# A change to a kernel

A Trainium2 kernel in raw Bass. Each change is traced through the code before it is run; then its result is given, and at the end why.

## The inputs

From the reference program:

~~~python
kernel_name = 'mk_sandwich_d1_jaxref_r4_2019e7'
~~~

The reference program's inputs, by name, type and shape:

~~~text
L0_attn_x: float32 [4, 1024, 512]
L0_attn_w_qkv: float32 [1536, 512]
L0_attn_b_qkv: float32 [1536]
L0_attn_w_out: float32 [512, 512]
L0_attn_b_out: float32 [512]
L0_ffn_router_weight: float32 [8, 512]
L0_ffn_gate_up_proj: float32 [8, 704, 512]
L0_ffn_down_proj: float32 [8, 512, 352]
L0_ffn_sh_gate_w: float32 [1408, 512]
L0_ffn_sh_up_w: float32 [1408, 512]
L0_ffn_sh_down_w: float32 [512, 1408]
L0_ffn_shared_gate_w: float32 [1, 512]
~~~

## The kernel

This version passes the check below. Parts that the changes do not touch are left out, as marked.

~~~python
import itertools
import math
from contextlib import ExitStack
import numpy as np
import concourse.bass as bass
from concourse import mybir
ALU = mybir.AluOpType
ACT = mybir.ActivationFunctionType
F32 = mybir.dt.float32
F32R = mybir.dt.float32r
I32 = mybir.dt.int32
AX = mybir.AxisListType
P = 128
D = 512
KT = D // P
HEADS, HD = 16, 32
GH = P // HD
G = HEADS // GH
TOK = 512
NC = TOK // P
NB = 8
SEQ = 1024
NCH = NB * NC
E, I_MOE, I_SH = 8, 352, 1408
NT = I_SH // P
NF = NB * NT
R = E + 1
EPS = 1e-5
RSQRT_GUESS = float(0x5F3759DF)
UNIT = 768
WGU, WDN = 2, 3
RAW = 3
NW = 16
WAS = 4
WAR = 2 * KT
RWW = (KT - 1) * R + P
GT = 256
NG = (2 * NB * TOK + E * (GT - 1)) // GT
SUB = GT // P
NJ = NG * SUB
NZ = NG // 3
ZROWS = NJ * P // NZ
GU = 2 * I_MOE
DT = 3
DROWS = (P, P, I_MOE - 2 * P)
XG = 8
FS = 16
DX = D + 2
NY = 3
BEFORE = 7
INTERLEAVED = 62
PERIOD, FILL_FROM = 44, 60
F_MOE = BEFORE * NT
PLACES = {
# ... lines 55 to 81 left out
    "SM4": (61.47,),
    "CM": (63.97,),
    "RK": (64.43,),
    "C2": (69,),
    "sc": (61.09, 70,),
    "PG": (66.45,),
    "W": (),
    "ws": (),
}
OPENING = {
# ... lines 92 to 108 left out
ARGS = {"Z": (NC, G), "S": (NC, G), "IP": (NC, 2)}
def attention_offsets(a):
    s = []
    for kind, places in PLACES.items():
        if a == 0:
            places = OPENING.get(kind, places)
        shape = ARGS.get(kind, (len(places),) if len(places) > 1 else ())
        for args, at in zip(itertools.product(*(range(n) for n in shape)), places):
            s.append((at, (kind, a, *args)))
    if a == 0:
        for i in range(NZ):
            s.append((20 + 8 * (i // G) + i % G, ("zf", a, i)))
    return s
def ffn_parts(n):
    first = [("GA", n)]
    second = [("UP", n), ("SI", n)]
    third = []
    f, t = divmod(n, NT)
    if n % F_MOE:
        first.insert(0, ("HH", n - 1))
        first.insert(1, ("HL", n - 1))
    if n + 1 < NF:
        first.insert(0, ("SPL", n + 1, 0))
        second.insert(0, ("SPL", n + 1, 1))
        for half in range(2):
            u = 2 * (n + 1) + half + RAW
            if u < 2 * NF:
                (first, second)[half].insert(1, ("raw", u))
    if n % F_MOE:
        third += ffn_down(n - 1)
    if t == 0 and n != F_MOE:
        first.insert(0, ("xti", f))
    return [first, second, third]
def ffn_last(n):
    return [("HH", n), ("HL", n)] + ffn_down(n)
def ffn_down(n):
    f, t = divmod(n, NT)
    out = [("DN", n)]
    if t == NT - 1:
        for c in range(NC):
            out += [("EV", f, c), ("sho", f, c)]
    return out
def moe_step(j):
    g, s = divmod(j, SUB)
    out = []
    live = j < NJ
    def split(kind, n):
        if g + 1 < NG and live:
            out.append((kind, g + 1, n))
    if live:
        out += [("GU", j, 0)]
    if j:
        out += [("HT", j - 1)]
    if s == 0:
        split("WG", 0)
    if live:
        out += [("GU", j, 1)]
        if j + 1 < NJ:
            out += [("XT", j + 1)]
    split("WG" if s == 0 else "WD", 1 if s == 0 else 0)
    if live:
        out += [("GU", j, 2), ("GU", j, 3), ("MS", j)]
    if j:
        out += [("MD", j - 1), ("yo", j - 1)]
        if j - 1 + XG < NJ:
            out += [("xg", j - 1 + XG)]
    for n in ((2, 3) if s == 0 else (1, 2)):
        split("WG" if s == 0 else "WD", n)
    if live:
        if s == 0 and g + 3 < NG:
            out += [("rgu", g + 3)]
        if s == 1 and g + 2 < NG:
            out += [("rdn", g + 2)]
    return out
def final_chunk(q):
    return [("FX", q), ("fo", q)] + ([("fl", q + FS)] if q + FS < NCH else [])
PASSES = {"T1": 2, "QK": 12, "V": 12, "KT": 2, "S": 4, "IP": 6, "ST": 4, "OUT": 12, "T2": 2, "R1": 12, "R2": 2, "RK": 1,
          "GA": 12, "UP": 12, "DN": 12}
def passes(pieces):
    return sum(PASSES.get(p[0], 0) for p in pieces)
def schedule():
    seq = []
    placed = sorted(((PERIOD * a + at, piece) for a in range(NB) for at, piece in attention_offsets(a)),
                    key=lambda x: x[0])
    parts = [p for n in range(INTERLEAVED) for p in ffn_parts(n)]
    total = sum(max(1, passes([p])) for at, p in placed if at >= FILL_FROM) + sum(passes(p) for p in parts)
    given, filled = 0, 0
# ... lines 196 to 212 left out
        parts = ffn_parts(n)
# ... lines 214 to 226 left out
    seq += [("xti", BEFORE)]
    for j in range(NJ + 1):
        seq += moe_step(j)
    for q in range(FS):
        seq += [("fl", q)]
    tiles = NF - F_MOE
    queue = []
    for b in range(BEFORE):
        queue += [[("FA", NC * b + c)] for c in range(NC)]
        queue += [[("FR", b)]]
        queue += [final_chunk(NC * b + c) for c in range(NC)]
    done_ = 0
    span = 3 * tiles - 6
    for i in range(3 * tiles):
        n = F_MOE + i // 3
        for p in ffn_parts(n)[i % 3]:
            if p[0] not in ("EV", "sho"):
                seq += [p]
        upto = min(len(queue), (i + 1) * len(queue) // (NT * 3 - 3))
        for p in queue[done_:upto]:
            seq += p
        done_ = max(done_, upto)
    for p in ffn_last(NF - 1):
        if p[0] == "EV":
            seq += [("FA", NC * p[1] + p[2])]
# ... lines 252 to 257 left out
PIECES = schedule()
PARTS = {"N1A": "V", "N1B": "V", "N1": "A", "W": "AV", "T1": "PAV", "QK": "PA", "V": "PV", "KT": "PV", "Z": "A", "S": "PV",
         "IP": "PAV", "ST": "PV", "OUT": "PV", "LO": "V", "LN": "A", "L": "V", "LX": "A", "T2": "PAV", "R1": "PA", "R2": "PV",
         "SM1": "AV", "SM2": "V", "SM3": "V", "SM4": "V", "CM": "V", "RK": "PV", "PG": "V", "C2": "V",
         "SPL": "AV", "GA": "P", "UP": "P", "SI": "AV", "HH": "A", "HL": "V", "DN": "P", "EV": "A",
         "WG": "AV", "WD": "AV", "GU": "P", "HT": "PAV", "XT": "PAV", "MS": "AV", "MD": "PA",
         "FA": "V", "FR": "V", "FX": "AV",
         "zf": "G", "xin": "S", "xr": "S", "ws": "S", "x1o": "G", "xto": "G", "sc": "G", "sho": "G", "xg": "S", "rgu": "G", "rdn": "G",
         "wa": "S", "raw": "S", "xti": "S", "yo": "G", "fl": "S", "fo": "S"}
ORDER = {e: [p for p in PIECES if e in PARTS[p[0]]] for e in "PAVSG"}
PLACE = {e: {p: i + 1 for i, p in enumerate(ORDER[e])} for e in "PAV"}
BANKED = [p for p in ORDER["P"] if p[0] in
          ("T1", "QK", "V", "KT", "S", "IP", "ST", "OUT", "T2", "R1", "R2", "RK")]
ALONE = sum(p in BANKED for p in ORDER["P"][:ORDER["P"].index(("GA", 0))])
BANK = {p: i % 8 if i < ALONE else 6 + i % 2 for i, p in enumerate(BANKED)}
def bank_before(piece):
    i = BANKED.index(piece)
    return next((p for p in reversed(BANKED[:i]) if BANK[p] == BANK[piece]), None)
def last_alone(bank):
    return next(p for p in reversed(BANKED[:ALONE]) if BANK[p] == bank)
def done(engine, *piece):
    return PLACE[engine][piece]
R_THR = 0
R_LE = R_THR + 16
R_GIDX = R_LE + E * E
R_PCOL = R_GIDX + NG
R_TRI = R_PCOL + 1
R_W = R_TRI + P
def build(nc, x, w_att, w_ffn, w_gu, w_dn, w_router, b_qk, b_v, b_out, t_mask, t_dq, t_dk, t_lam, t_blk, t_ident,
          t_rank, t_newton, t_route, t_ids, out):
    x_d = x.rearrange("(b c p) d -> b c p d", b=NB, c=NC)
    out_d = out.rearrange("(n p) d -> n p d", p=P)
    x1_d = nc.dram_tensor("x1_scratch", [NCH, P, D], F32, kind="Internal").ap()
    xt_d = nc.dram_tensor("xt_scratch", [NB, 2, P, KT * TOK], F32, kind="Internal").ap()
    acc_d = nc.dram_tensor("ffn_out", [NB * TOK + P, D], F32, kind="Internal").ap()
    ws_d = nc.dram_tensor("att_w_split", [NW, 2, P, D], F32, kind="Internal").ap()
    xs_d = nc.dram_tensor("x1_normed_by_expert", [NJ * P, DX], F32, kind="Internal").ap()
    wgu_d = w_gu.rearrange("e p n -> (e p) n")
    wdn_d = w_dn.rearrange("e p n -> (e p) n")
    with ExitStack() as ctx:
        def sb(name, shape, dt=F32, scope=ctx):
            return scope.enter_context(nc.sbuf_tensor(name, [P] + shape, dt))
        def sem(name):
            return ctx.enter_context(nc.semaphore(name))
# ... lines 302 to 307 left out
        cw2 = sb("combine_second", [NC])
        ids = sb("token_id", [NCH + 1], I32)
        sig = sb("shared_gate", [NCH])
        posf = sb("pos", [2, NC])
        posi = sb("pos_int", [NCH, 2], I32)
# ... lines 313 to 315 left out
        raw = sb("ffn_w_raw", [RAW, UNIT])
# ... lines 317 to 321 left out
        def ffn_small(scope, tag):
            hid = sb("hidden" + tag, [TOK], scope=scope)
            return (hid, hid, sb("hidden_hi" + tag, [TOK], F32R, scope=scope),
                    sb("hidden_lo" + tag, [TOK], F32R, scope=scope))
# ... lines 326 to 349 left out
        xn2 = sb("x1_normed", [NC, DX], scope=phase1)
# ... lines 351 to 366 left out
        x1 = sb("x1", [2, D], scope=phase1)
# ... lines 368 to 373 left out
        before = sb("chosen_before", [NC + 1, E], scope=phase1)
# ... lines 375 to 387 left out
        def wa_raw(u):
            i = u % WAR
            if i < KT:
                return raw_flat[:, i * D:(i + 1) * D]
            return (shs if i < KT + 2 else o)[:, i % 2, :]
# ... lines 393 to 408 left out
        phase2.close()
        phase3 = ExitStack()
        small3 = ffn_small(phase3, "_late")
        fsh = sb("fin_shared", [FS, D], scope=phase3)
        fx1 = sb("fin_x1", [FS, D], scope=phase3)
        fst = sb("fin_stats", [NC, 6], scope=phase3)
        fmv = sb("fin_mean_var", [2, NC, 2], scope=phase3)
        fvs = sb("fin_var_scaled", [4, NC], scope=phase3)
        frstd, frtmp = sb("fin_rstd", [2, NC], scope=phase3), sb("fin_rstd_tmp", [NC], scope=phase3)
        fshift = sb("fin_shift", [2, NC], scope=phase3)
        phase3.close()
        ps = ctx.enter_context(nc.psum_tensor("banks", [P, 8, D], F32))
        acc = ps[:, 0:4, :]
# ... lines 422 to 427 left out
        p_piece, a_piece, v_piece = sem("pe_piece"), sem("act_piece"), sem("dve_piece")
# ... lines 429 to 434 left out
        x1_out = [sem(f"x1_out{i}") for i in range(2)]
        xt_out = sem("xT_out")
        xt_in = [sem(f"xT_in{k}") for k in range(KT)]
        xs_zero, acc_zero, unused_id = sem("x1_by_expert_zero"), sem("ffn_out_zero"), sem("unused_row_id")
        xs_out = [sem(f"x1_by_expert_out{i}") for i in range(NC)]
        sh_out = [sem(f"shared_out{i}") for i in range(2)]
        raw_in = [sem(f"raw_in{i}") for i in range(RAW)]
        xg_in = [sem(f"moe_x_in{i}") for i in range(XG)]
        rgu_in = [sem(f"moe_gu_in{i}") for i in range(2)]
        rdn_in = sem("moe_dn_in")
        y_out = sem("moe_y_added")
        fin_in = [sem(f"fin_in{i}") for i in range(FS)]
        out_stored = [sem(f"out_stored{i}") for i in range(FS)]
        N_CONST, N_LATE = 3, 11
        def small(n):
            return small1 if n < F_MOE else small3
        def pool_piece(pool, kind, *args):
            if kind == "zf":
                a, i = args
                pool.wait_ge(p_piece, done("P", "S", a, *divmod(i, G)))
                if i == 0:
                    pool.wait_ge(const_p, 1)
# ... lines 457 to 461 left out
            elif kind == "x1o":
                a, c = args
                pool.wait_ge(v_piece, done("V", "L", a, c // 2))
                pool.dma_start(out=x1_d[NC * a + c], in_=x1[:, c % 2, :]).then_inc(x1_out[c % 2], 16)
            elif kind == "xto":
                a, = args
                pool.wait_ge(v_piece, done("V", "T2", a, NC - 1))
                pool.dma_start(out=xt_d[a, 0], in_=xs_hi[:, :, :].rearrange("p k t -> p (k t)").bitcast(F32)).then_inc(xt_out, 16)
                pool.dma_start(out=xt_d[a, 1], in_=xs_lo[:, :, :].rearrange("p k t -> p (k t)").bitcast(F32)).then_inc(xt_out, 16)
            elif kind == "sc":
                a, k = args
                pool.wait_ge(v_piece, done("V", "C2", a) if k else max(done("V", "RK", a), done("V", "SM4", a)))
                if (a, k) == (0, 0):
                    pool.wait_ge(xs_zero, 16 * NZ)
                for c in range(NC):
                    pool.indirect_dma_start(
                        out=xs_d[:, :], out_offset=bass.IndirectOffsetOnAxis(ap=posi[:, NC * a + c, k:k + 1], axis=0),
                        in_=xn2[:, c, :], in_offset=None).then_inc(xs_out[c], 16)
            elif kind == "sho":
                f, c = args
                pool.wait_ge(a_piece, done("A", "EV", f, c))
                pool.dma_start(out=acc_d[(NC * f + c) * P:(NC * f + c + 1) * P, :], in_=shs[:, c % 2, :]).then_inc(sh_out[c % 2], 16)
            elif kind == "rgu":
                g, = args
                if g == 0:
                    pool.wait_ge(a_piece, done("A", "SM1", NB - 1))
                    pool.wait_ge(xt_out, 16 * 2 * NB)
                    for i in range(2):
                        pool.wait_ge(x1_out[i], 16 * NCH // 2)
                    pool.wait_ge(v_piece, done("V", "PG", NB - 1))
                if g >= 2:
                    pool.wait_ge(v_piece, done("V", "WG", g - 2, KT - 1))
                pool.indirect_dma_start(
                    out=rgu[:, g % 2, :], out_offset=None, in_=wgu_d[:, :],
                    in_offset=bass.IndirectOffsetOnAxis(ap=widx[:, g:g + 1], axis=0)).then_inc(rgu_in[g % 2], 16)
            elif kind == "rdn":
                g, = args
                if g:
                    pool.wait_ge(v_piece, done("V", "WD", g - 1, DT - 1))
                pool.indirect_dma_start(
                    out=rdn[:, :], out_offset=None, in_=wdn_d[:, :],
                    in_offset=bass.IndirectOffsetOnAxis(ap=widx[:, g:g + 1], axis=0)).then_inc(rdn_in, 16)
            elif kind == "yo":
                j, = args
                pool.wait_ge(a_piece, done("A", "MD", j))
                if j:
                    pool.wait_ge(y_out, 16 * j)
                else:
                    pool.wait_ge(acc_zero, 16)
                    for i in range(2):
                        pool.wait_ge(sh_out[i], 16 * BEFORE * NC // 2)
                pool.indirect_dma_start(
                    out=acc_d[:, :], out_offset=bass.IndirectOffsetOnAxis(ap=xg[:, j % XG, D + 1:DX].bitcast(I32), axis=0),
                    in_=y[:, j % NY, :], in_offset=None, compute_op=ALU.add).then_inc(y_out, 16)
        def last_use(a, u):
            if u < 0:
                a, u = a - 1, u + NW
            return ("QK", a, u) if u < 8 else ("V" if u < 12 else "OUT", a, NC - 1)
        def w_landed(a, u):
            return 32 * ((a - 1) * (NW // WAS) + u // WAS + 1)
        def sp_piece(sp, kind, *args):
# ... lines 523 to 527 left out
            elif kind == "xr":
                a, c = args
                n = a * (NC // 2) + c // 2
                if n:
                    sp.wait_ge(x1_out[c % 2], 16 * n)
                    sp.wait_ge(a_piece, done("A", "LX", *divmod(n - 1, 2)))
                sp.dma_start(out=x1[:, c % 2, :], in_=x_d[a, c]).then_inc(xr_in[c % 2], 16)
            elif kind == "wa":
                a, u = args
# ... lines 537 to 552 left out
            elif kind == "raw":
# ... lines 554 to 556 left out
                else:
                    sp.wait_ge(v_piece, done("V", "SPL", *divmod(u - RAW, 2)))
                sp.dma_start(out=raw[:, u % RAW, :], in_=w_ffn[u // 2 % NT, u % 2]).then_inc(raw_in[u % RAW], 16)
            elif kind == "xti":
                f, = args
                sp.wait_ge(xt_out, 16 * 2 * (f + 1))
                if f:
                    sp.wait_ge(p_piece, done("P", "UP", f * NT - 1))
                for k in range(KT):
                    for i, dst in ((0, xt_hi), (1, xt_lo)):
                        sp.dma_start(out=dst[:, k, :].bitcast(F32),
                                     in_=xt_d[f, i][:, k * TOK:(k + 1) * TOK]).then_inc(xt_in[k], 16)
            elif kind == "xg":
                j, = args
                if j >= XG:
                    sp.wait_ge(y_out, 16 * (j - XG + 1))
                if j == 0:
                    sp.wait_ge(a_piece, done("A", "SM1", NB - 1))
                    sp.wait_ge(xt_out, 32 * NB)
                    for c in range(NC):
                        sp.wait_ge(xs_out[c], 32 * NB)
                sp.dma_start(out=xg[:, j % XG, :], in_=xs_d[j * P:(j + 1) * P, :]).then_inc(xg_in[j % XG], 16)
            elif kind == "fl":
                q, = args
                if q == 0:
                    sp.wait_ge(p_piece, done("P", "MD", NJ - 1))
                    sp.wait_ge(y_out, 16 * NJ)
                if q >= FS:
                    sp.wait_ge(out_stored[q % FS], 16 * (q // FS))
                sp.dma_start(out=fsh[:, q % FS, :], in_=acc_d[q * P:(q + 1) * P, :]).then_inc(fin_in[q % FS], 16)
                sp.dma_start(out=fx1[:, q % FS, :], in_=x1_d[q]).then_inc(fin_in[q % FS], 16)
            elif kind == "fo":
                q, = args
                sp.wait_ge(v_piece, done("V", "FX", q))
                sp.dma_start(out=out_d[q], in_=fx1[:, q % FS, :]).then_inc(out_stored[q % FS], 16)
        def fin_in_count(q):
            return 32 * (q // FS + 1)
        def three(pe, out_ap, l_hi, l_lo, r_hi, r_lo, start, stop):
            pe.matmul(out_ap, l_hi, r_hi, start=start, stop=False)
            pe.matmul(out_ap, l_hi, r_lo, start=False, stop=False)
            return pe.matmul(out_ap, l_lo, r_hi, start=False, stop=stop)
        def bank_of(piece):
            return ps[:, BANK[piece], :]
        def pe_evicted(pe, old):
            if "A" in PARTS[old[0]]:
                pe.wait_ge(a_piece, done("A", *old))
            if "V" in PARTS[old[0]]:
                pe.wait_ge(v_piece, done("V", *old))
        def pe_bank(pe, piece):
            old = bank_before(piece)
            if old:
                pe_evicted(pe, old)
            return bank_of(piece)
        def pe_attention(pe, piece):
# ... lines 611 to 653 left out
            elif kind == "IP":
                c, half = args
                pe.wait_ge(v_piece, max(done("V", "S", a, c, 2 * half + 1), done("V", "V", a, c), done("V", "KT", a, c)))
                for gl in range(2):
                    g = 2 * half + gl
# ... lines 659 to 693 left out
            elif kind == "RK":
                pe.wait_ge(v_piece, done("V", "CM", a))
                pe.matmul(b[:, 0:(NC + 1) * E], ones[:, :], before[:, :, :].rearrange("p c e -> p (c e)"),
                          start=True, stop=False)
# ... lines 698 to 700 left out
        def pe_ffn(pe, kind, n):
            f, t = divmod(n, NT)
            if kind in ("GA", "UP"):
# ... lines 704 to 709 left out
                if n == F_MOE:
                    pe.wait_ge(v_piece, done("V", "MS", NJ - 1))
                part = kind == "UP"
                dst = up_ps if part else gate_ps
# ... lines 714 to 721 left out
            else:
                h_hi, h_lo = small(n)[2:]
                pe.wait_ge(v_piece, done("V", "HL", n))
                if n == F_MOE:
                    pe.wait_ge(a_piece, done("A", "MD", NJ - 1))
                for c in range(NC):
                    cs = slice(c * P, (c + 1) * P)
# ... lines 729 to 735 left out
        def pe_moe(pe, kind, j, *args):
            g = j // SUB
            if kind == "GU":
                k, = args
                pe.wait_ge(v_piece, done("V", "WG", g, k))
                if k == 0:
                    pe.wait_ge(v_piece, done("V", "XT", j))
                    if j == 0:
                        pe.wait_ge(v_piece, done("V", "SI", F_MOE - 1))
                    elif j == 1:
                        pe.wait_ge(a_piece, done("A", "EV", BEFORE - 1, 1))
                    else:
                        pe.wait_ge(v_piece, done("V", "MS", j - 2))
# ... lines 749 to 768 left out
            elif kind == "MD":
                pe.wait_ge(v_piece, done("V", "HT", j))
                pe.wait_ge(v_piece, done("V", "WD", g, DT - 1))
                if j < 2:
                    pe.wait_ge(a_piece, done("A", "EV", BEFORE - 1, 2 + j))
                else:
                    pe.wait_ge(a_piece, done("A", "MD", j - 2))
# ... lines 776 to 779 left out
        def chunked(b):
            return b.rearrange("p (k t) -> p k t", t=P)
        def act_attention(act, piece):
# ... lines 783 to 804 left out
            elif kind == "LX":
# ... lines 806 to 810 left out
                for i in range(2):
                    if a:
                        act.wait_ge(xs_out[2 * h + i], 32 * a)
                    op = act.activation(xn2[:, 2 * h + i, 0:D], x1[:, i, :], ACT.Identity, bias=lshift[:, i:i + 1],
                                        scale=lrstd[:, i:i + 1])
# ... lines 816 to 829 left out
            elif kind == "Z":
# ... lines 831 to 833 left out
                if 4 * c + g >= 2:
                    act.wait_ge(p_piece, done("P", "S", a, *divmod(4 * c + g - 2, G)))
                for j in range(GH):
                    r = slice(j * HD, (j + 1) * HD)
# ... lines 838 to 847 left out
            elif kind == "SM1":
                act.wait_ge(v_piece, done("V", "SM1", a))
                act.activation(sm["z"][:, :, :], lg[:, :, E:R], ACT.Exp, scale=-1.0)
                op = act.activation(sm["e"][:, :, :], sm["d"][:, :, :], ACT.Exp)
            op.then_inc(a_piece, 1)
        def act_ffn(act, kind, n, *args):
# ... lines 854 to 867 left out
            elif kind == "SI":
                act.wait_ge(p_piece, done("P", "GA", n))
                if n:
                    act.wait_ge(v_piece, done("V", "HL", n - 1))
                if n == F_MOE:
                    act.wait_ge(y_out, 16 * NJ)
                op = act.activation(sg[:, :], gate_ps, ACT.Silu)
            elif kind == "HH":
                act.wait_ge(v_piece, done("V", "SI", n))
# ... lines 877 to 880 left out
        def act_evict(act, f, c):
            q = NC * f + c
            act.wait_ge(p_piece, done("P", "DN", f * NT + NT - 1))
            if q >= 2:
                act.wait_ge(sh_out[c % 2], 16 * (q // 2))
            act.wait_ge(v_piece, done("V", "SM4", f))
            act.activation(shs[:, c % 2, :], acc[:, c, :], ACT.Copy, scale=sig[:, q:q + 1]).then_inc(a_piece, 1)
        def act_moe(act, kind, i, *args):
            if kind == "WG":
# ... lines 890 to 915 left out
            elif kind == "MD":
                act.wait_ge(p_piece, done("P", "MD", i))
                if i >= NY:
                    act.wait_ge(y_out, 16 * (i - NY + 1))
                op = act.activation(y[:, i % NY, :], mout[i % 2], ACT.Copy, scale=xg[:, i % XG, D:D + 1])
            op.then_inc(a_piece, 1)
        def act_final(act, q):
            b, c = divmod(q, NC)
            act.wait_ge(fin_in[q % FS], fin_in_count(q))
            act.wait_ge(v_piece, done("V", "FR", b))
            act.activation(fx1[:, q % FS, :], fx1[:, q % FS, :], ACT.Identity,
                           bias=fshift[:, b % 2, c:c + 1]).then_inc(a_piece, 1)
        steps = [0]
        def chain(ve, op):
            steps[0] += 1
            op.then_inc(v_step, 1)
            ve.wait_ge(v_step, steps[0])
        def rsqrt(ve, var, n, vs, y_, t):
            chain(ve, ve.scalar_tensor_tensor(out=vs, in0=var.unsqueeze(1).to_broadcast([P, 4, n]), scalar=EPS,
                                              in1=newton[:, :].unsqueeze(2).to_broadcast([P, 4, n]), op0=ALU.add,
                                              op1=ALU.mult))
            chain(ve, ve.tensor_scalar(y_.bitcast(I32), vs[:, 0, :].bitcast(I32), -0.5, RSQRT_GUESS, ALU.mult,
                                       ALU.add))
            for i in range(3):
                if n == 1:
                    chain(ve, ve.scalar_tensor_tensor(out=t, in0=y_, scalar=vs[:, i + 1, 0:1], in1=y_,
                                                      op0=ALU.mult, op1=ALU.mult))
                else:
                    chain(ve, ve.tensor_tensor(t, y_, y_, ALU.mult))
                    chain(ve, ve.tensor_tensor(t, t, vs[:, i + 1, :], ALU.mult))
                chain(ve, ve.scalar_tensor_tensor(out=y_, in0=t, scalar=3.0, in1=y_, op0=ALU.add, op1=ALU.mult))
        def normalisers(ve, mean_var, n, vs, y_, t, shift):
            rsqrt(ve, mean_var[:, :, 1], n, vs, y_, t)
            return ve.scalar_tensor_tensor(out=shift, in0=mean_var[:, :, 0], scalar=-1.0, in1=y_, op0=ALU.mult,
                                           op1=ALU.mult)
        def pair_stats(ve, src):
            for i in range(2):
                op = ve.bn_stats(pst[:, i, :], src[:, i, :])
            chain(ve, op)
            for i in range(2):
                op = ve.bn_aggr(pmv[:, i, :], pst[:, i, :])
            chain(ve, op)
        def wide(t):
            return t.to_broadcast([P, NC, E])
        def first_of_largest(ve, src, largest, onehot):
            chain(ve, ve.tensor_reduce(sm[largest][:, :, :], sm[src][:, :, :], AX.X, ALU.max))
            chain(ve, ve.tensor_tensor(sm["oh"][:, :, :], sm[src][:, :, :], wide(sm[largest][:, :, :]), ALU.is_equal))
            chain(ve, ve.tensor_tensor(sm["key"][:, :, :], sm["oh"][:, :, :],
                                       rank[:, :].unsqueeze(1).to_broadcast([P, NC, E]), ALU.mult))
            chain(ve, ve.tensor_reduce(sm["km"][:, :, :], sm["key"][:, :, :], AX.X, ALU.max))
            return ve.tensor_tensor(onehot, sm["key"][:, :, :], wide(sm["km"][:, :, :]), ALU.is_equal)
        def dve_attention(ve, piece):
# ... lines 968 to 1029 left out
            elif kind == "L":
# ... lines 1031 to 1038 left out
                if n:
                    ve.wait_ge(a_piece, done("A", "LX", *divmod(n - 1, 2)))
                op = normalisers(ve, pmv, 2, pvs[:, :, :], lrstd[:, :], prtmp[:, :], lshift[:, :])
            elif kind == "R2":
# ... lines 1043 to 1048 left out
            elif kind == "SM2":
                ve.wait_ge(a_piece, done("A", "SM1", a))
                chain(ve, ve.tensor_reduce(sm["sum"][:, :, :], sm["e"][:, :, :], AX.X, ALU.add))
                chain(ve, ve.reciprocal(sm["rcp"][:, :, :], sm["sum"][:, :, :]))
                chain(ve, ve.tensor_tensor(sm["p"][:, :, :], sm["e"][:, :, :], wide(sm["rcp"][:, :, :]), ALU.mult))
                op = first_of_largest(ve, "p", "m1", oh[0][:, blk4, :])
            elif kind == "SM3":
                ve.wait_ge(v_piece, done("V", "SM2", a))
                chain(ve, ve.scalar_tensor_tensor(out=sm["d"][:, :, :], in0=oh[0][:, blk4, :], scalar=-4.0,
                                                  in1=sm["p"][:, :, :], op0=ALU.mult, op1=ALU.add))
                op = first_of_largest(ve, "d", "m2", oh[1][:, blk4, :])
            elif kind == "SM4":
                ve.wait_ge(v_piece, done("V", "SM3", a))
                chain(ve, ve.tensor_tensor(sm["s"][:, :, :], sm["m1"][:, :, :], sm["m2"][:, :, :], ALU.add))
                chain(ve, ve.reciprocal(sm["rs"][:, :, :], sm["s"][:, :, :]))
                ve.tensor_copy(xn2[:, :, D + 1].bitcast(I32), ids[:, blk4])
                ve.tensor_tensor(xn2[:, :, D], sm["m1"][:, :, 0], sm["rs"][:, :, 0], ALU.mult)
                chain(ve, ve.tensor_tensor(cw2[:, :], sm["m2"][:, :, 0], sm["rs"][:, :, 0], ALU.mult))
                chain(ve, ve.tensor_scalar(sm["s"][:, :, :], sm["z"][:, :, :], 1.0, None, ALU.add))
                op = ve.reciprocal(sig[:, blk4], sm["s"][:, :, 0])
            elif kind == "C2":
                for c in range(NC):
                    ve.wait_ge(xs_out[c], 32 * a + 16)
                op = ve.tensor_copy(xn2[:, :, D], cw2[:, :])
            elif kind == "CM":
                ve.wait_ge(v_piece, done("V", "SM3", a))
                ve.tensor_tensor(chosen[:, :, :], oh[0][:, blk4, :], oh[1][:, blk4, :], ALU.add)
                if a:
# ... lines 1077 to 1113 left out
            elif kind == "PG":
                gidx = route[:, R_GIDX:R_GIDX + NG]
                pcol = route[:, R_PCOL:R_PCOL + 1]
                ve.wait_ge(v_piece, done("V", "RK", a))
                ve.tensor_scalar(later[:, :], gidx, total[:, 0:1], None, ALU.is_ge)
                ve.tensor_tensor(past[:, :, :], gidx.unsqueeze(2).to_broadcast([P, NG, E]),
# ... lines 1120 to 1177 left out
        def dve_final(ve, kind, i):
            if kind == "FA":
                b, c = divmod(i, NC)
                ve.wait_ge(fin_in[i % FS], fin_in_count(i))
                if b >= BEFORE:
                    ve.wait_ge(p_piece, done("P", "DN", NF - 1))
                    chain(ve, ve.scalar_tensor_tensor(out=fsh[:, i % FS, :], in0=acc[:, c, :], scalar=sig[:, i:i + 1],
                                                      in1=fsh[:, i % FS, :], op0=ALU.mult, op1=ALU.add))
                op = ve.bn_stats(fst[:, c, :], fsh[:, i % FS, :])
            elif kind == "FR":
                ve.wait_ge(v_piece, done("V", "FA", NC * i + NC - 1))
                s = i % 2
                for c in range(NC):
                    op = ve.bn_aggr(fmv[:, s, c, :], fst[:, c, :])
                chain(ve, op)
                rsqrt(ve, fmv[:, s, :, 1], NC, fvs[:, :, :], frstd[:, s, :], frtmp[:, :])
                op = ve.scalar_tensor_tensor(out=fshift[:, s, :], in0=fmv[:, s, :, 0], scalar=-1.0, in1=frstd[:, s, :],
                                             op0=ALU.mult, op1=ALU.mult)
            else:
                b, c = divmod(i, NC)
                ve.wait_ge(a_piece, done("A", "FX", i))
                op = ve.scalar_tensor_tensor(out=fx1[:, i % FS, :], in0=fsh[:, i % FS, :], scalar=frstd[:, b % 2, c:c + 1],
                                             in1=fx1[:, i % FS, :], op0=ALU.mult, op1=ALU.add)
            op.then_inc(v_piece, 1)
        block = ctx.enter_context(nc.Block())
        ATT = ("N1A", "N1B", "N1", "W", "T1", "QK", "V", "KT", "Z", "S", "IP", "ST", "OUT", "LO", "LN", "L", "LX", "T2", "R1", "R2",
               "SM1", "SM2", "SM3", "SM4", "CM", "RK", "PG", "C2")
        FFN = ("SPL", "GA", "UP", "SI", "HH", "HL", "DN")
        MOE = ("WG", "WD", "GU", "HT", "XT", "MS", "MD")
        @block.sync
        def _(sp):
            for p in ORDER["S"]:
                sp_piece(sp, *p)
            for i in range(FS):
                sp.wait_ge(out_stored[i], 16 * (NCH // FS))
        @block.gpsimd
        def _(pool):
            pool.memset(unused_row, 0.0).then_inc(const_p, 1)
            pool.dma_start(out=rw_raw, in_=w_router).then_inc(late_in, 16)
            pool.dma_start(out=bv[:, :], in_=b_v.partition_broadcast(P)).then_inc(late_in, 16)
            pool.dma_start(out=bo[:, :], in_=b_out.partition_broadcast(P)).then_inc(late_in, 16)
            for dst, src in ((mask, t_mask), (dq, t_dq), (dk, t_dk), (lam, t_lam), (blk, t_blk), (rank, t_rank),
                             (route, t_route), (ids, t_ids)):
                pool.dma_start(out=dst[tuple([slice(None)] * len(dst.shape))], in_=src).then_inc(late_in, 16)
            for p in ORDER["G"]:
                pool_piece(pool, *p)
        @block.tensor
        def _(pe):
            pe.wait_ge(const_in, 16 * N_CONST)
            for p in ORDER["P"]:
                if p == ("R1", 0):
                    pe.wait_ge(const_v, 8)
                    pe.wait_ge(const_a, 1)
                if p[0] in ATT:
                    pe_attention(pe, p)
                elif p[0] in FFN:
                    pe_ffn(pe, *p)
                else:
                    pe_moe(pe, *p)
        @block.scalar
        def _(act):
            for dst, src in ((newton, t_newton), (ident, t_ident), (bqk, b_qk)):
                act.dma_start(out=dst[:, :], in_=src).then_inc(const_in, 16)
            act.wait_ge(const_v, 7)
            for p in ORDER["A"]:
                if p == ("QK", 0, 0):
                    act.wait_ge(const_in, 16 * N_CONST)
                elif p == ("LN", 0, 0):
                    act.wait_ge(late_in, 16 * N_LATE)
                    act.copy(rw_hi[:, :], rw_raw).then_inc(const_a, 1)
                if p[0] in ATT:
                    act_attention(act, p)
                elif p[0] in FFN:
                    act_ffn(act, *p)
                elif p[0] in MOE:
                    act_moe(act, *p)
                elif p[0] == "EV":
                    act_evict(act, *p[1:])
                else:
                    act_final(act, *p[1:])
        @block.vector
        def _(ve):
            ve.memset(qz[:, :, :, :], 0.0).then_inc(const_v, 1)
            ve.memset(state[:, :, :], 0.0).then_inc(const_v, 1)
            ve.memset(ones[:, :], 1.0).then_inc(const_v, 1)
            for t in (had, had_end, total, owner):
                ve.memset(t[:, :], 0.0).then_inc(const_v, 1)
            late = next(p for p in ORDER["V"] if p[0] in ("V", "KT"))
            for p in ORDER["V"]:
                if p == ("N1B", 0):
                    ve.wait_ge(const_in, 16 * N_CONST)
                elif p == late:
                    ve.wait_ge(late_in, 16 * N_LATE)
                    ve.wait_ge(const_p, 1)
                    ve.tensor_copy(unused_row[:, D + 1:DX].bitcast(I32), ids[:, NCH:NCH + 1]).then_inc(unused_id, 1)
                elif p == ("L", 0, 0):
                    ve.wait_ge(const_a, 1)
                    ve.tensor_tensor(rw_lo[:, :], rw_raw, rw_hi[:, :].bitcast(F32), ALU.subtract).then_inc(const_v, 1)
                if p[0] in ATT:
                    dve_attention(ve, p)
                elif p[0] in FFN:
                    dve_ffn(ve, *p)
                elif p[0] in MOE:
                    dve_moe(ve, *p)
                else:
                    dve_final(ve, *p)
def decay_tables():
# ... lines 1285 to 1295 left out
    return {
# ... lines 1297 to 1302 left out
        "rank": np.tile(np.arange(E, 0, -1, dtype=f), (P, 1)),
        "newton": np.tile(np.array([64, -64, -16, -4], f), (P, 1)),
    }
def route_table():
    f = np.float32
    t = np.zeros((P, R_W), f)
    e, p, g = np.arange(E), np.arange(P), np.arange(NG)
    t[:, R_THR:R_THR + 16] = GT * np.arange(16)
    t[:, R_LE:R_LE + E * E] = (e[None, :] <= e[:, None]).reshape(-1)
    t[:, R_GIDX:R_GIDX + NG] = GT * g
    t[:, R_PCOL] = p
    t[:, R_TRI:R_TRI + P] = p[:, None] < p[None, :]
    return t
def kernel(L0_attn_x, L0_attn_w_qkv, L0_attn_b_qkv, L0_attn_w_out, L0_attn_b_out, L0_ffn_router_weight,
# ... lines 1317 to 1320 left out
    A = np.asarray
# ... lines 1322 to 1325 left out
    def stationary(w):
        return w.reshape(NT, P, KT, P).transpose(0, 3, 2, 1).reshape(NT, P, D)
# ... lines 1328 to 1348 left out
    args = {n: nc.dram_tensor(n, list(a.shape), mybir.dt.from_np(a.dtype), kind="ExternalInput").ap()
            for n, a in arrays.items()}
    out = nc.dram_tensor("out", [NB * TOK, D], F32, kind="ExternalOutput").ap()
# ... lines 1352 to 1355 left out
~~~

## The check

Each version is built for the chip and then run in the instruction-level simulator with its race detector on. The run must end, and the outputs must be finite and agree with the reference within bounds. A version can fail by a data race, a semaphore race, a deadlock, NaN or inf, wrong values, a read of memory that it has not written, or a refusal by the build. The simulator fills memory that was never written with NaN and refuses most reads of bytes that still belong to an earlier tile. The race detector takes semaphore waits and drains, with what follows from them, as order. Queue order serves between TensorE's matmuls and transposes, except in the row-tile case below; on another engine it does not order a compute instruction's write after an earlier compute instruction's read, whatever the distance. It also counts as data races, when nothing orders them, two engines on one PSUM bank and 32-partition quadrant, reads included; two matmuls from different row tiles of one tiling mode into one bank and quadrant; and two Pool instructions in which different Q7 cores both read or both write the same 16 partitions, the cores being counted from each operand's start partition. A wait on an engine's compute instruction covers its earlier compute instructions. Most reads of SBUF or PSUM bytes last written under another tensor's name are refused, padding included.

## Change 1, to the kernel above

~~~diff
--- before.py
+++ after.py
@@ -44,7 +44,9 @@
 DT = 3
 DROWS = (P, P, I_MOE - 2 * P)
 XG = 8
-FS = 16
+FW = 16
+LEAD = 8
+FINALS_FROM = 4
 DX = D + 2
 NY = 3
 BEFORE = 7
@@ -82,8 +84,7 @@
     "SM4": (61.47,),
     "CM": (63.97,),
     "RK": (64.43,),
-    "C2": (69,),
-    "sc": (61.09, 70,),
+    "sc": (61.09,),
     "PG": (66.45,),
     "W": (),
     "ws": (),
@@ -181,7 +182,7 @@
             out += [("rdn", g + 2)]
     return out
 def final_chunk(q):
-    return [("FX", q), ("fo", q)] + ([("fl", q + FS)] if q + FS < NCH else [])
+    return [("FX", q), ("fo", q)]
 PASSES = {"T1": 2, "QK": 12, "V": 12, "KT": 2, "S": 4, "IP": 6, "ST": 4, "OUT": 12, "T2": 2, "R1": 12, "R2": 2, "RK": 1,
           "GA": 12, "UP": 12, "DN": 12}
 def passes(pieces):
@@ -227,25 +228,21 @@
     seq += [("xti", BEFORE)]
     for j in range(NJ + 1):
         seq += moe_step(j)
-    for q in range(FS):
-        seq += [("fl", q)]
-    tiles = NF - F_MOE
     queue = []
     for b in range(BEFORE):
-        queue += [[("FA", NC * b + c)] for c in range(NC)]
+        for c in range(NC):
+            q = NC * b + c
+            queue += [([("fl", i) for i in range(LEAD + 1)] if q == 0 else [("fl", q + LEAD)] if q + LEAD < NCH else []) + [("FA", q)]]
         queue += [[("FR", b)]]
         queue += [final_chunk(NC * b + c) for c in range(NC)]
-    done_ = 0
-    span = 3 * tiles - 6
-    for i in range(3 * tiles):
-        n = F_MOE + i // 3
-        for p in ffn_parts(n)[i % 3]:
-            if p[0] not in ("EV", "sho"):
-                seq += [p]
-        upto = min(len(queue), (i + 1) * len(queue) // (NT * 3 - 3))
-        for p in queue[done_:upto]:
+    parts = [part for n in range(F_MOE, NF) for part in ffn_parts(n)]
+    given = 0
+    for i, part in enumerate(parts):
+        seq += [p for p in part if p[0] not in ("EV", "sho")]
+        upto = max(0, (i - FINALS_FROM + 1) * len(queue) // (len(parts) - FINALS_FROM))
+        for p in queue[given:upto]:
             seq += p
-        done_ = max(done_, upto)
+        given = max(given, upto)
     for p in ffn_last(NF - 1):
         if p[0] == "EV":
             seq += [("FA", NC * p[1] + p[2])]
@@ -258,12 +255,12 @@
 PIECES = schedule()
 PARTS = {"N1A": "V", "N1B": "V", "N1": "A", "W": "AV", "T1": "PAV", "QK": "PA", "V": "PV", "KT": "PV", "Z": "A", "S": "PV",
          "IP": "PAV", "ST": "PV", "OUT": "PV", "LO": "V", "LN": "A", "L": "V", "LX": "A", "T2": "PAV", "R1": "PA", "R2": "PV",
-         "SM1": "AV", "SM2": "V", "SM3": "V", "SM4": "V", "CM": "V", "RK": "PV", "PG": "V", "C2": "V",
+         "SM1": "AV", "SM2": "V", "SM3": "V", "SM4": "V", "CM": "V", "RK": "PV", "PG": "V",
          "SPL": "AV", "GA": "P", "UP": "P", "SI": "AV", "HH": "A", "HL": "V", "DN": "P", "EV": "A",
          "WG": "AV", "WD": "AV", "GU": "P", "HT": "PAV", "XT": "PAV", "MS": "AV", "MD": "PA",
-         "FA": "V", "FR": "V", "FX": "AV",
+         "FA": "V", "FR": "V", "FX": "A",
          "zf": "G", "xin": "S", "xr": "S", "ws": "S", "x1o": "G", "xto": "G", "sc": "G", "sho": "G", "xg": "S", "rgu": "G", "rdn": "G",
-         "wa": "S", "raw": "S", "xti": "S", "yo": "G", "fl": "S", "fo": "S"}
+         "wa": "S", "raw": "S", "xti": "S", "yo": "G", "fl": "S", "fo": "G"}
 ORDER = {e: [p for p in PIECES if e in PARTS[p[0]]] for e in "PAVSG"}
 PLACE = {e: {p: i + 1 for i, p in enumerate(ORDER[e])} for e in "PAV"}
 BANKED = [p for p in ORDER["P"] if p[0] in
@@ -287,7 +284,6 @@
           t_rank, t_newton, t_route, t_ids, out):
     x_d = x.rearrange("(b c p) d -> b c p d", b=NB, c=NC)
     out_d = out.rearrange("(n p) d -> n p d", p=P)
-    x1_d = nc.dram_tensor("x1_scratch", [NCH, P, D], F32, kind="Internal").ap()
     xt_d = nc.dram_tensor("xt_scratch", [NB, 2, P, KT * TOK], F32, kind="Internal").ap()
     acc_d = nc.dram_tensor("ffn_out", [NB * TOK + P, D], F32, kind="Internal").ap()
     ws_d = nc.dram_tensor("att_w_split", [NW, 2, P, D], F32, kind="Internal").ap()
@@ -409,8 +405,7 @@
         phase2.close()
         phase3 = ExitStack()
         small3 = ffn_small(phase3, "_late")
-        fsh = sb("fin_shared", [FS, D], scope=phase3)
-        fx1 = sb("fin_x1", [FS, D], scope=phase3)
+        fsh = sb("fin_ffn_out", [NCH, D], scope=phase3)
         fst = sb("fin_stats", [NC, 6], scope=phase3)
         fmv = sb("fin_mean_var", [2, NC, 2], scope=phase3)
         fvs = sb("fin_var_scaled", [4, NC], scope=phase3)
@@ -436,6 +431,7 @@
         xt_out = sem("xT_out")
         xt_in = [sem(f"xT_in{k}") for k in range(KT)]
         xs_zero, acc_zero, unused_id = sem("x1_by_expert_zero"), sem("ffn_out_zero"), sem("unused_row_id")
+        second_weight = sem("second_weight")
         xs_out = [sem(f"x1_by_expert_out{i}") for i in range(NC)]
         sh_out = [sem(f"shared_out{i}") for i in range(2)]
         raw_in = [sem(f"raw_in{i}") for i in range(RAW)]
@@ -443,8 +439,8 @@
         rgu_in = [sem(f"moe_gu_in{i}") for i in range(2)]
         rdn_in = sem("moe_dn_in")
         y_out = sem("moe_y_added")
-        fin_in = [sem(f"fin_in{i}") for i in range(FS)]
-        out_stored = [sem(f"out_stored{i}") for i in range(FS)]
+        fin_in = [sem(f"fin_in{i}") for i in range(FW)]
+        out_stored = [sem(f"out_stored{i}") for i in range(FW)]
         N_CONST, N_LATE = 3, 11
         def small(n):
             return small1 if n < F_MOE else small3
@@ -462,21 +458,27 @@
             elif kind == "x1o":
                 a, c = args
                 pool.wait_ge(v_piece, done("V", "L", a, c // 2))
-                pool.dma_start(out=x1_d[NC * a + c], in_=x1[:, c % 2, :]).then_inc(x1_out[c % 2], 16)
+                pool.dma_start(out=out_d[NC * a + c], in_=x1[:, c % 2, :]).then_inc(x1_out[c % 2], 16)
             elif kind == "xto":
                 a, = args
                 pool.wait_ge(v_piece, done("V", "T2", a, NC - 1))
                 pool.dma_start(out=xt_d[a, 0], in_=xs_hi[:, :, :].rearrange("p k t -> p (k t)").bitcast(F32)).then_inc(xt_out, 16)
                 pool.dma_start(out=xt_d[a, 1], in_=xs_lo[:, :, :].rearrange("p k t -> p (k t)").bitcast(F32)).then_inc(xt_out, 16)
             elif kind == "sc":
-                a, k = args
-                pool.wait_ge(v_piece, done("V", "C2", a) if k else max(done("V", "RK", a), done("V", "SM4", a)))
-                if (a, k) == (0, 0):
+                a, = args
+                pool.wait_ge(v_piece, max(done("V", "RK", a), done("V", "SM4", a)))
+                if a == 0:
                     pool.wait_ge(xs_zero, 16 * NZ)
-                for c in range(NC):
-                    pool.indirect_dma_start(
-                        out=xs_d[:, :], out_offset=bass.IndirectOffsetOnAxis(ap=posi[:, NC * a + c, k:k + 1], axis=0),
-                        in_=xn2[:, c, :], in_offset=None).then_inc(xs_out[c], 16)
+                for k in range(2):
+                    for c in range(NC):
+                        pool.indirect_dma_start(
+                            out=xs_d[:, :], out_offset=bass.IndirectOffsetOnAxis(ap=posi[:, NC * a + c, k:k + 1], axis=0),
+                            in_=xn2[:, c, :], in_offset=None).then_inc(xs_out[c], 16)
+                    if k == 0:
+                        for c in range(NC):
+                            pool.wait_ge(xs_out[c], 32 * a + 16)
+                        pool.tensor_copy(xn2[:, :, D], cw2[:, :]).then_inc(second_weight, 1)
+                        pool.wait_ge(second_weight, a + 1)
             elif kind == "sho":
                 f, c = args
                 pool.wait_ge(a_piece, done("A", "EV", f, c))
@@ -513,6 +515,12 @@
                 pool.indirect_dma_start(
                     out=acc_d[:, :], out_offset=bass.IndirectOffsetOnAxis(ap=xg[:, j % XG, D + 1:DX].bitcast(I32), axis=0),
                     in_=y[:, j % NY, :], in_offset=None, compute_op=ALU.add).then_inc(y_out, 16)
+            elif kind == "fo":
+                q, = args
+                pool.wait_ge(a_piece, done("A", "FX", q))
+                if q >= FW:
+                    pool.wait_ge(out_stored[q % FW], 16 * (q // FW))
+                pool.dma_start(out=out_d[q], in_=fsh[:, q, :], accum_op=ALU.add).then_inc(out_stored[q % FW], 16)
         def last_use(a, u):
             if u < 0:
                 a, u = a - 1, u + NW
@@ -581,16 +589,11 @@
                 if q == 0:
                     sp.wait_ge(p_piece, done("P", "MD", NJ - 1))
                     sp.wait_ge(y_out, 16 * NJ)
-                if q >= FS:
-                    sp.wait_ge(out_stored[q % FS], 16 * (q // FS))
-                sp.dma_start(out=fsh[:, q % FS, :], in_=acc_d[q * P:(q + 1) * P, :]).then_inc(fin_in[q % FS], 16)
-                sp.dma_start(out=fx1[:, q % FS, :], in_=x1_d[q]).then_inc(fin_in[q % FS], 16)
-            elif kind == "fo":
-                q, = args
-                sp.wait_ge(v_piece, done("V", "FX", q))
-                sp.dma_start(out=out_d[q], in_=fx1[:, q % FS, :]).then_inc(out_stored[q % FS], 16)
+                if q >= FW:
+                    sp.wait_ge(v_piece, done("V", "FA", q - FW))
+                sp.dma_start(out=fsh[:, q, :], in_=acc_d[q * P:(q + 1) * P, :]).then_inc(fin_in[q % FW], 16)
         def fin_in_count(q):
-            return 32 * (q // FS + 1)
+            return 16 * (q // FW + 1)
         def three(pe, out_ap, l_hi, l_lo, r_hi, r_lo, start, stop):
             pe.matmul(out_ap, l_hi, r_hi, start=start, stop=False)
             pe.matmul(out_ap, l_hi, r_lo, start=False, stop=False)
@@ -869,8 +872,6 @@
                 act.wait_ge(p_piece, done("P", "GA", n))
                 if n:
                     act.wait_ge(v_piece, done("V", "HL", n - 1))
-                if n == F_MOE:
-                    act.wait_ge(y_out, 16 * NJ)
                 op = act.activation(sg[:, :], gate_ps, ACT.Silu)
             elif kind == "HH":
                 act.wait_ge(v_piece, done("V", "SI", n))
@@ -921,10 +922,9 @@
             op.then_inc(a_piece, 1)
         def act_final(act, q):
             b, c = divmod(q, NC)
-            act.wait_ge(fin_in[q % FS], fin_in_count(q))
             act.wait_ge(v_piece, done("V", "FR", b))
-            act.activation(fx1[:, q % FS, :], fx1[:, q % FS, :], ACT.Identity,
-                           bias=fshift[:, b % 2, c:c + 1]).then_inc(a_piece, 1)
+            act.activation(fsh[:, q, :], fsh[:, q, :], ACT.Identity, bias=fshift[:, b % 2, c:c + 1],
+                           scale=frstd[:, b % 2, c:c + 1]).then_inc(a_piece, 1)
         steps = [0]
         def chain(ve, op):
             steps[0] += 1
@@ -1066,10 +1066,6 @@
                 chain(ve, ve.tensor_tensor(cw2[:, :], sm["m2"][:, :, 0], sm["rs"][:, :, 0], ALU.mult))
                 chain(ve, ve.tensor_scalar(sm["s"][:, :, :], sm["z"][:, :, :], 1.0, None, ALU.add))
                 op = ve.reciprocal(sig[:, blk4], sm["s"][:, :, 0])
-            elif kind == "C2":
-                for c in range(NC):
-                    ve.wait_ge(xs_out[c], 32 * a + 16)
-                op = ve.tensor_copy(xn2[:, :, D], cw2[:, :])
             elif kind == "CM":
                 ve.wait_ge(v_piece, done("V", "SM3", a))
                 ve.tensor_tensor(chosen[:, :, :], oh[0][:, blk4, :], oh[1][:, blk4, :], ALU.add)
@@ -1178,12 +1174,12 @@
         def dve_final(ve, kind, i):
             if kind == "FA":
                 b, c = divmod(i, NC)
-                ve.wait_ge(fin_in[i % FS], fin_in_count(i))
+                ve.wait_ge(fin_in[i % FW], fin_in_count(i))
                 if b >= BEFORE:
                     ve.wait_ge(p_piece, done("P", "DN", NF - 1))
-                    chain(ve, ve.scalar_tensor_tensor(out=fsh[:, i % FS, :], in0=acc[:, c, :], scalar=sig[:, i:i + 1],
-                                                      in1=fsh[:, i % FS, :], op0=ALU.mult, op1=ALU.add))
-                op = ve.bn_stats(fst[:, c, :], fsh[:, i % FS, :])
+                    chain(ve, ve.scalar_tensor_tensor(out=fsh[:, i, :], in0=acc[:, c, :], scalar=sig[:, i:i + 1],
+                                                      in1=fsh[:, i, :], op0=ALU.mult, op1=ALU.add))
+                op = ve.bn_stats(fst[:, c, :], fsh[:, i, :])
             elif kind == "FR":
                 ve.wait_ge(v_piece, done("V", "FA", NC * i + NC - 1))
                 s = i % 2
@@ -1193,23 +1189,18 @@
                 rsqrt(ve, fmv[:, s, :, 1], NC, fvs[:, :, :], frstd[:, s, :], frtmp[:, :])
                 op = ve.scalar_tensor_tensor(out=fshift[:, s, :], in0=fmv[:, s, :, 0], scalar=-1.0, in1=frstd[:, s, :],
                                              op0=ALU.mult, op1=ALU.mult)
-            else:
-                b, c = divmod(i, NC)
-                ve.wait_ge(a_piece, done("A", "FX", i))
-                op = ve.scalar_tensor_tensor(out=fx1[:, i % FS, :], in0=fsh[:, i % FS, :], scalar=frstd[:, b % 2, c:c + 1],
-                                             in1=fx1[:, i % FS, :], op0=ALU.mult, op1=ALU.add)
             op.then_inc(v_piece, 1)
         block = ctx.enter_context(nc.Block())
         ATT = ("N1A", "N1B", "N1", "W", "T1", "QK", "V", "KT", "Z", "S", "IP", "ST", "OUT", "LO", "LN", "L", "LX", "T2", "R1", "R2",
-               "SM1", "SM2", "SM3", "SM4", "CM", "RK", "PG", "C2")
+               "SM1", "SM2", "SM3", "SM4", "CM", "RK", "PG")
         FFN = ("SPL", "GA", "UP", "SI", "HH", "HL", "DN")
         MOE = ("WG", "WD", "GU", "HT", "XT", "MS", "MD")
         @block.sync
         def _(sp):
             for p in ORDER["S"]:
                 sp_piece(sp, *p)
-            for i in range(FS):
-                sp.wait_ge(out_stored[i], 16 * (NCH // FS))
+            for i in range(FW):
+                sp.wait_ge(out_stored[i], 16 * (NCH // FW))
         @block.gpsimd
         def _(pool):
             pool.memset(unused_row, 0.0).then_inc(const_p, 1)
~~~

### Trace

1. The diff, hunk by hunk.
 - Constants: `FS` becomes `FW = 16`; `LEAD = 8` and `FINALS_FROM = 4` are added.
 - `PLACES`: `C2` goes, and `sc` has one place, so its piece is `("sc", a)`.
 - `final_chunk`: only `FX`, `fo`.
 - `schedule`: `fl` moves into the queue, which is spread over the late FFN parts.
 - `PARTS`: `FX` on ACT alone, `fo` on Pool.
 - `x1_d` removed; `x1o` stores into `out_d`.
 - `fsh` becomes `[NCH, D]`; `fx1` goes.
 - New semaphore `second_weight`; `fin_in` and `out_stored` sized by `FW`.
 - `sc`: both scatters, with a Pool `tensor_copy` of `cw2` into `xn2[:, :, D]` between them.
 - `fo`: accumulating DMA into `out_d`. `fl`: one load per chunk, waiting on `FA`. `fin_in_count`: 16 per turn.
 - `SI`: the ACT wait `y_out, 16 * NJ` at `n == F_MOE` is removed.
 - `act_final`: in place on `fsh`, with scale; its `fin_in` wait goes. V pieces `C2` and `FX` are removed.

2. Space. Before: `fsh` and `fx1`, 16 * 512 * 4 * 2 = 65536 bytes. After: 32 * 512 * 4 = 65536. `fst` and the later small tensors keep their offsets, and `small3` is still allocated first.

3. Schedule arithmetic. `queue` holds 7 * (4 + 1 + 4) = 63 items. `parts` holds 11 * 3 = 33. At i = 3, `upto` is 0; at i = 4 it is 63 // 29 = 2; at i = 32 it is 29 * 63 // 29 = 63, so the queue is emptied. `fl` 0..8 come with FA 0, `fl` q + 8 with FA q, and `fl` 31 with FA 23. The four FA pieces of block 7 follow `ffn_last`; every `fl` precedes its FA.

4. Do the `fl` and `fin_in` counts close? `fl` 16 waits `done("V", "FA", 0)` and is emitted with FA 8. FA 0 already waited `fin_in[0] >= 16`, so the second increment cannot meet the first wait, and FA 16 waits 32. Distinct `fsh` rows also remove the old buffer reuse. The q = 0 load still waits `MD` of the last step and `y_out, 16 * NJ`, so the `fsh` region is free of MoE readers.

5. `sc`, first trip, a = 0. Pool waits RK and SM4, then `xs_zero`. Four scatters raise each `xs_out[c]` to 16, and the wait is 32 * 0 + 16. The copy then overwrites column D, increments `second_weight` to 1, and Pool waits for 1 before the second scatters, ending at 32. For a = 3 the figures are 112, 4 and 128; for a = 7 they are 240, 8 and 256. `xg` waits 32 * 8 = 256. Each wait needs every increment issued so far, so no partial completion can satisfy it. The copy has SBUF operands only, which the Trainium skill allows on GPSIMD.

6. Can SM4 of block a + 1 overwrite `cw2` or `xn2[:, :, D]` while Pool or the DMA still reads, now that V has no C2? ACT's `LX` waits `xs_out[2 * h + i], 32 * a`, where a is its own block, so it follows the previous block's second scatter. That scatter was issued after `second_weight`. `LX` feeds the normalised block and the router, ACT's SM1 waits V's SM1, V's SM2 waits ACT's SM1, then SM3 and SM4 follow. The chain covers both the copy and the DMA reads.

7. Does `sc` hang Pool? Its new waits are on its own DMAs and its own copy only; the wait on RK was already at place 61.09. Removing two placed pieces per block shifts the fill slightly, with lines 196 to 212 left out. OPENING is also left out; a two-place `sc` there would break the unpacking, but no printed line shows one.

8. `out_d` as the holder of x1. `x1o` writes `out_d[NC * a + c]`; `fo` later adds to the same row. The Trainium skill says an accumulate must wait for the earlier DMA's semaphore. Pool itself waits `x1_out[i], 16 * NCH // 2` = 256 for both at rgu 0, long before any `fo`. Rows differ between `fo` pieces, and `fo` 16 waits `out_stored[0] >= 16`. The final SP waits of 32 match two stores each. Accumulation belongs to GpSimd's queue per the same page, and `fo` is on Pool.

9. Values: `FX` forms rstd * ffn + shift, and the DMA adds x1. The former result was ffn * rstd + (x1 + shift). The two agree apart from rounding.

10. `act_final` without the `fin_in` wait: V's FR(b) waits FA(4b + 3), and each FA waited `fin_in`. The ACT wait on FR therefore covers the load and the `bn_stats` read before the in-place write.

11. Is `frstd[:, b % 2]` overwritten by FR(b + 2) while ACT still reads for block b? V's removed FX used to wait on ACT. For b = 0, FX of chunk 3 is queue index 8, emitted at i = 8; FR(2) is index 22, emitted at i = 14. SI parts lie at i = 10 and 13. V's half of SI consumes `sg`, which ACT's half writes, so it must wait on an ACT piece behind those FX (the line itself is left out in dve_ffn). For b = 5 the last FX is at i = 28, SI comes at i = 31, and FR(7) is after all parts. Each reuse has such a part between.

12. The removed `y_out` wait in SI. It held ACT, and through V's SI the writes of `hid`, `hidden_hi` and `hidden_lo` in `small3`, until the last `yo` had read `y` and `xg`. Does `small3`, the first 6 KiB of phase 3, overlay either of them? The phase 2 allocations are in left-out lines 393 to 408. If it overlays weights or other PE/ACT/V buffers, PE's waits on `MS` and `MD` of NJ - 1 give some order; if it overlays `y` or `xg`, nothing printed orders the DMA reads before the writes. This stays undecided, and no printed line shows the overlap.

13. Forecast. The counts, the copy, the accumulation and the reuse of statistics close. The riskiest new access is the Pool copy into `xn2[:, :, D]`, closed by `pool.wait_ge(second_weight, a + 1)` on one side and the `xs_out` wait in `LX` on the other. The remaining danger is a data race through the removed `y_out` wait, dependent on an unprinted layout. A pass is the likelier outcome.

Verdict before the run: it passes the check (chance of passing: 69 in 100).

### Result

The version passed the check.

## Why change 1 passed

A near version failed with a semaphore race:

~~~text
SemaphoreRace: DVE (I-24132) waits for semaphore $163 fin_in0 >= 16, which can be met by SP (I-1177) (incremented it to 16) and also by SP (I-1185) (incremented it to 32): on hardware the wait may pass after either.
~~~

From that version to this one:

~~~diff
--- before.py
+++ after.py
@@ -45,5 +45,5 @@
 DROWS = (P, P, I_MOE - 2 * P)
 XG = 8
-FW = 8
+FW = 16
 LEAD = 8
 FINALS_FROM = 4
@@ -519,4 +519,6 @@
                 q, = args
                 pool.wait_ge(a_piece, done("A", "FX", q))
+                if q >= FW:
+                    pool.wait_ge(out_stored[q % FW], 16 * (q // FW))
                 pool.dma_start(out=out_d[q], in_=fsh[:, q, :], accum_op=ALU.add).then_inc(out_stored[q % FW], 16)
         def last_use(a, u):
@@ -588,4 +590,6 @@
                     sp.wait_ge(p_piece, done("P", "MD", NJ - 1))
                     sp.wait_ge(y_out, 16 * NJ)
+                if q >= FW:
+                    sp.wait_ge(v_piece, done("V", "FA", q - FW))
                 sp.dma_start(out=fsh[:, q, :], in_=acc_d[q * P:(q + 1) * P, :]).then_inc(fin_in[q % FW], 16)
         def fin_in_count(q):
~~~

The easiest place to break is a `fin_in` semaphore that two loads share. `fl` q and `fl` q + `FW` both increment `fin_in[q % FW]`, and SP issues the `fl` pieces of one queue item without a wait on V between them unless told to. The line that guards it is `sp.wait_ge(v_piece, done("V", "FA", q - FW))`: `fl` 16 starts only after FA 0 has met `fin_in[0] >= 16`, and so on up to `fl` 31 behind FA 15.

The near version had `FW = 8`, no such wait, and the first queue item issuing `fl` 0 to 8. `fl` 0 and `fl` 8 therefore both fed `fin_in[0]`. The message shows this: a DVE wait `fin_in0 >= 16` can be met by SP I-1177 or by I-1185. With `FW = 8` the first two increments of `fin_in[0]` come from `fl` 0 and `fl` 8, and the only DVE wait for 16 on it is that of FA 0. `FW = 16` alone would move the pair to `fl` 0 and `fl` 16. The schedule puts SP's `raw` pieces between those two, and their waits on V's `SPL` come behind FA 0, so that mix may be ordered without the new line; it is not run.

The rule comes from the message, and the Trainium skill's DMA page agrees: two DMAs in flight on one semaphore can fill its count before the first has landed. In the kernel before the change, the `out_stored` wait before a second load followed the store, FX and FA of that slot.

On a chip. No chip run of this version is shown, and a pass in the simulator leaves that open.

The trace in hindsight. The forecast was right. Step 4 decided it: it closes the shared `fin_in` count with the FA wait, which is what the near version lacked. Recounts agree: 63 queue items over 33 parts, FX of chunk 3 at i = 8, FR(2) at i = 14, and 65536 bytes before and after.

Step 13 ranks the Pool copy as riskiest; the near run shows the `fin_in` count was the sharper one. Step 7 leaves OPENING open, and the build settles it. Step 12 leaves the dropped `y_out` wait open because of left-out lines; the pass settles that for the simulator's detector only. Step 11 rests on V's SI wait, which is left out.

To carry over. When loads are issued ahead on a ring of DMA semaphores, check that the load which reuses a semaphore is ordered after the consumer's wait for its previous count, or after the increments which that wait counted; a wider ring alone only sets the sharing pair further apart, and the order then rests on whatever other waits lie between.
